# A change to a kernel

A Trainium2 kernel in raw Bass. Each change is traced through the code before it is run; then its result is given, and at the end why.

## The inputs

From the reference program:

~~~python
kernel_name = 'mk_metaformer_d4_conv_nhwc128_r4_5825f9'
~~~

The reference program's inputs, by name, type and shape:

~~~text
x: float32 [32, 16, 16, 32]
L0_conv_w_qkv: float32 [32, 384]
L0_conv_w_out: float32 [128, 32]
L0_conv_b_out: float32 [32]
L0_conv_ln_scale: float32 [32]
L0_ffn_sigma: float32 [16]
L0_ffn_phi: float32 [1024, 16]
L0_ffn_M_u: float32 [4, 3, 32, 32]
L0_ffn_M_phi_plus: float32 [4, 16, 32, 32]
L0_ffn_M_phi_minus: float32 [4, 16, 32, 32]
L0_ffn_log_weights: float32 [4]
L0_ffn_gumbel: float32 [4]
L1_conv_Wa1: float32 [32, 16]
L1_conv_ba1: float32 [16]
L1_conv_Wa2: float32 [32, 16]
L1_conv_ba2: float32 [16]
L1_conv_Wb1: float32 [32, 16]
L1_conv_bb1: float32 [16]
L1_conv_Wb2: float32 [32, 16]
L1_conv_bb2: float32 [16]
L1_conv_ln2_g: float32 [16]
L1_conv_ln2_b: float32 [16]
L1_conv_Wg: float32 [32, 32]
L1_conv_bg: float32 [32]
L1_conv_Wz: float32 [16, 32]
L1_conv_bz: float32 [32]
L1_ffn_W: float32 [32, 32]
L1_ffn_V: float32 [32, 32]
L1_ffn_gamma: float32 [32]
L1_ffn_beta: float32 [32]
L2_conv_W: float32 [9, 32, 32]
L2_ffn_gate_w: float32 [16, 32]
L2_ffn_gate_b: float32 [16]
L2_ffn_weight1: float32 [16, 33, 128]
L2_ffn_weight2: float32 [16, 129, 32]
L3_conv_W: float32 [9, 32, 32]
L3_ffn_W: float32 [32, 32]
L3_ffn_V: float32 [32, 32]
L3_ffn_gamma: float32 [32]
L3_ffn_beta: float32 [32]
~~~

## The kernel

This version passes the check below. Parts that the changes do not touch are left out, as marked.

~~~python
import math
from contextlib import ExitStack
import numpy as np
import concourse.bass as bass
from concourse import mybir
F32 = mybir.dt.float32
I32 = mybir.dt.int32
ALU = mybir.AluOpType
ACT = mybir.ActivationFunctionType
AX = mybir.AxisListType.X
P = 128
B, H, W, C = 32, 16, 16, 32
T = H * W
NQ = P // C
G = B // NQ
NT = T // NQ
CH = 4
BANK = G * T // CH
# ... lines 19 to 22 left out
FRACS = 4
AR = 3
CT = 16
E, HID, TOPK = 16, 128, 8
# ... lines 27 to 33 stand in the diff
FILT_FROM = 5
BUSY_DRAIN = 1
ACT_BD, ACT_BD_FIRST = 3, 2
RES = 8
# ... lines 38 to 45 left out
TRI_ORDER = [2, 3, 0, 1]
DFT_BANKS = [6, 7, 0, 1, 2, 5, 3, 7]
FILTER_ROWS = [(at + to, rows) for at in (0, 64)
               for to, rows in ((0, slice(0, KF)), (KF, slice(64, 64 + AR)), (KF + AR, slice(KF + AR, 64)))]
# ... lines 50 to 53 left out
CONSTS = [("centre", P), ("mean32", P), ("ident", P), ("quarter", P), ("ones", 1), ("par16", 8)]
# ... lines 55 to 57 left out
W_LATE = [("wa", P), ("wb", P), ("wg", P), ("ab_bias", 4 * CT), ("bg", 1), ("wz", 8 * C), ("wz_rows", P), ("g2", 1),
# ... lines 59 to 64 left out
def fourier():
# ... lines 66 to 69 left out
    near = np.concatenate([cos, -inner, inner, middle], axis=1)
    parts = {"near": near, "far": near * np.tile((-1.0) ** np.arange(FREQ), 4),
             "tok": np.concatenate([cos, np.where(first, flip[:, None], -sin)], axis=1),
             "back": np.concatenate([np.where(first[:, None], 1.0, 2.0) * cos.T,
                                     np.where(first[:, None], flip, -2.0 * sin.T)], axis=1) / T}
    return np.concatenate([parts[n] for n, _ in W_FFT], axis=1).astype(np.float32)
def build(nc, force_steps=False, **d):
    x, out = d["x"], d["out"]
    with ExitStack() as ctx:
# ... lines 79 to 85 left out
        xn = sb("xn", [P, G * T])
        xnQ = xn[:, :].rearrange("p (g t) -> p g t", g=G)
# ... lines 88 to 90 left out
        rs = sb("rs", [P, 2, BANK])
# ... lines 92 to 99 left out
        bank = ctx.enter_context(nc.psum_tensor("bank", [P, 8, BANK], F32))
# ... lines 101 to 108 left out
        centre = c_["centre"]
# ... lines 110 to 156 left out
        wz_rows, b2 = c_["wz_rows"][0:CT, :], c_["b2"][0:CT, :]
        bz2 = sb("bz2", [P, 1])
# ... lines 159 to 167 left out
        def S(name):
            if name not in s:
                s[name] = sem(name)
            return s[name]
# ... lines 172 to 177 left out
        def flat(a, j):
            return a[:, j * BANK:(j + 1) * BANK]
        xQf = xQ[:, :, :].rearrange("p g t -> p (g t)")
        xRf = xR[:, :, :].rearrange("p t b -> p (t b)")
        LN_TRI, LN_RNN = 3, 4
        def grid_cols(a, k):
            return a.rearrange("p (n j) -> p n j", j=W)[:, :, 4 * k:4 * k + 4]
        LN_EPS = [LN_CONV, LN_TOK, LN_TOK, LN_CONV, LN_TOK, LN_CONV, LN_TOK, LN_CONV, LN_TOK]
        def ln_at(k):
            return CH * k - (3 if k > 2 else 0)
        def norm_of(i):
            return i // CH if i < ln_at(2) + 1 else (i + 3) // CH
        def var_bank(i):
            return [2, 4, 6, 4, 6, 6, 6, 6, 6][norm_of(i)] + i % 2
        def centre_bank(i):
            k = norm_of(i)
            j = i - ln_at(k)
            return {0: CH + j, 2: CH + j, LN_TRI: TRI_ORDER[j]}.get(k, j)
        def ln_centre(pe, i, src):
            pe.matmul(bank[:, centre_bank(i), :], centre, src, start=True, stop=True).then_inc(S("ln_centred"), 1)
        def ln_spread(pe, i):
            pe.wait_ge(S("ln_squared"), i + 1)
            if i >= 2:
                pe.wait_ge(S("ln_logged"), i - 1)
            pe.matmul(bank[:, var_bank(i), :], mean32, sq[:, i % 2, :], start=True, stop=True)\
                .then_inc(S("ln_var"), 1)
        def ln_pe(pe, k, src, ready, centre_of=ln_centre):
            ready(0)
            centre_of(pe, ln_at(k), src(0))
            for j in range(CH):
# ... lines 208 to 210 left out
                ln_spread(pe, ln_at(k) + j)
        def ln_centre_r(pe, i, src):
            q = i - ln_at(norm_of(i))
            for r in range(NQ):
                last = pe.matmul(bank[C * r:C * r + C, q, :], centre[:, C * q:C * q + C], src[:, :, r:T:NQ],
                                 start=True, stop=True)
            last.then_inc(S("ln_centred"), 1)
        def ln_pe_r(pe, k, src, ready):
# ... lines 219 to 223 left out
            def centre_of(pe, i, s):
                q = i - ln_at(norm_of(i))
                if q >= STRIP_Q:
                    ln_centre(pe, i, strips[:, q - STRIP_Q, :])
# ... lines 228 to 230 left out
        def centre_images(pe, k, j):
            for q in range(STRIP_Q):
                for r in range(NQ):
                    last = pe.matmul(bank[C * r:C * r + C, q, 2 * TC * j:2 * TC * j + 2 * TC],
                                     centre[:, C * q:C * q + C], xQ[:, 2 * j:2 * j + 2, r:T:NQ], start=True, stop=True)
                if j == CH - 1:
                    last.then_inc(S("ln_centred"), 1)
        def ln_pe_images(pe, k):
            def centre_strip(q):
                pe.wait_ge(S("strips"), NQ_STRIPS * R_NORMS.index(k) + q - STRIP_Q + 1)
                ln_centre(pe, ln_at(k) + q, strips[:, q - STRIP_Q, :])
            ln_spread(pe, ln_at(k))
            centre_strip(2)
            ln_spread(pe, ln_at(k) + 1)
            centre_strip(3)
            ln_spread(pe, ln_at(k) + 2)
            ln_spread(pe, ln_at(k) + 3)
# ... lines 248 to 254 left out
        def centre_tok(pe, j):
            for g in (2 * j, 2 * j + 1):
                for h in range(2):
                    at_ = 2 * (g % 2) + h
                    last = pe.matmul(bank[:, j, at_ * P:at_ * P + P], xQ[:, g, HT * h:HT * h + HT], centre,
                                     start=True, stop=True)
            last.then_inc(S("tok_centred"), 1)
        def centre_rows(pe):
            for q in range(NQ):
                for r in range(NQ):
                    last = pe.matmul(bank[C * r:C * r + C, CH, q * P:q * P + P], centre[:, C * q:C * q + C],
                                     xQ[:, :, r:TC:NQ], start=True, stop=True)
            last.then_inc(S("ln_centred"), 1)
        def ln_apply_r(dve, q, i):
            dve.tensor_tensor(xn[:, :].rearrange("p (n q g) -> p q g n", g=G, q=NQ)[:, q], by_batch(bank[:, q, :]),
                              by_batch(rs[:, i % 2, :]), ALU.mult).then_inc(S("ln_applied"), 1)
        def ln_square(act, i):
            act.wait_ge(S("ln_centred"), i + 1)
            if i >= 2:
                act.wait_ge(S("ln_var"), i - 1)
            act.activation(sq[:, i % 2, :], bank[:, centre_bank(i), :], ACT.Square).then_inc(S("ln_squared"), 1)
        def ln_rstd(act, i):
# ... lines 277 to 279 left out
            act.activation(lnv[:, i % 2, :], bank[:, var_bank(i), :], ACT.Ln, bias=LN_EPS[norm_of(i)])\
                .then_inc(S("ln_logged"), 1)
            act.wait_ge(S("ln_logged"), i + 1)
            if i >= 2:
                act.wait_ge(S("ln_applied"), i - 1)
            act.activation(rs[:, i % 2, :], lnv[:, i % 2, :], ACT.Exp, scale=-0.5).then_inc(S("ln_rstd"), 1)
# ... lines 286 to 291 left out
        def ln_dve(dve, k, apply=None):
            for j in range(CH):
                i = ln_at(k) + j
                dve.wait_ge(S("ln_rstd"), i + 1)
                if apply is None:
                    dve.tensor_tensor(flat(xn, j), bank[:, j, :], rs[:, i % 2, :], ALU.mult)\
                        .then_inc(S("ln_applied"), 1)
# ... lines 299 to 324 left out
        a_bd = cut(64 * 8 * 16).rearrange("p (m g i) -> p m g i", m=64, g=8)
        ab_pre = cut(2048)
# ... lines 327 to 332 left out
        b_s = cut(2048).rearrange("p (m h) -> p m h", h=2 * W)
        zc = cut(1024)
        gate = cut(2048)
        zq = ab_pre[:, 0:1024]
# ... lines 337 to 343 stand in the diff
        z_ = cut(G * T).rearrange("p (h r n g) -> p h r n g", h=2, r=RES, g=HALF)
        y_old = cut(PASS * G).rearrange("p (h n g) -> p h n g", h=2, g=HALF)
        moved = cut(2)
        yT = cut(2 * G * PASS).rearrange("p (k g c) -> p k g c", k=2, g=G)
# ... lines 348 to 365 left out
        ln_src = {0: lambda j: chunkQ(xQ, j), LN_RNN: lambda j: grid_cols(xQf, j)}
# ... lines 367 to 381 left out
        FIRST_OUT, LAST_OUT = slice(LAST_RES + 1, RES), slice(0, LAST_RES + 1)
# ... lines 383 to 394 left out
        def load_x(engine, half, qs):
            gs = slice(G // 2 * half, G // 2 * half + G // 2)
# ... lines 397 to 430 left out
        def _(pool):
            n = [0]
            def link(ins):
                n[0] += 1
                ins.then_inc(S("pool_step"), 1)
                pool.wait_ge(S("pool_step"), n[0])
# ... lines 437 to 440 left out
            def q_normalise(u):
                pool.wait_ge(S("q_weight"), u + 1)
                link(pool.tensor_tensor(qn[:, u % QN, :], qe[:, u % 2, :], qn[:, u % QN, :], ALU.mult))
                pool.sem_inc(S("q_norm"), 1)
            pool.wait_ge(S("sig4"), 1)
            link(pool.tensor_scalar(phi_cols[:, 0:T:2], phi_cols[:, 0:T:2], sig4[:, :], None, ALU.mult))
            link(pool.tensor_scalar(phi_cols[:, 1:T:2], phi_cols[:, 1:T:2], odd_sig4[:, :], None, ALU.mult))
            pool.sem_inc(S("phi_cols"), 1)
            for u in range(U):
                q_normalise(u)
                if u < FRACS - 1:
                    pool.wait_ge(S("wm_scaled"), u + 2)
                    m = wm_raw[:, u + 1, :]
                    link(pool.tensor_tensor(m, m, wm_raw[:, u, :], ALU.add))
# ... lines 455 to 460 left out
            def add_states(i):
# ... lines 462 to 464 left out
                with pool.If(by_steps != 0):
                    pool.wait_ge(S("y_final"), i + 1)
                    for r in range(RES):
# ... lines 468 to 474 stand in the diff
            def guess(i):
                for h in range(2):
                    link(pool.memset(y_[:, h, RES - 1, 1:PASS + 1, :], 0.5))
# ... lines 478 to 484 left out
        def _(pe):
            mm = pe.matmul
            def full(ps, lhsT, rhs):
                return mm(ps, lhsT, rhs, start=True, stop=True)
# ... lines 489 to 495 left out
            def centre_x(j):
                pe.wait_ge(S("xq_in"), j + 1)
                ln_centre(pe, j, ln_src[0](j))
            centre_x(0)
            centre_x(1)
            ln_spread(pe, 0)
            centre_x(2)
            ln_spread(pe, 1)
            centre_x(3)
            def filters(m):
# ... lines 506 to 511 left out
                two = [slice(64 * half, 64 * half + 64) for half in range(2)]
# ... lines 513 to 532 left out
            def filter_spectra():
                pe.wait_ge(S("w_fft_in"), 16)
                pe.wait_ge(S("phi_t"), 1)
                mm(bank[:, 4, :], phi_t[:, 0, :], f_far, start=True, stop=False)
                mm(bank[:, 4, :], phi_t[:, 1, :], f_near, start=False, stop=True)
# ... lines 538 to 540 left out
            def attn_proj(u):
                j, q = divmod(u, NQ)
                pe.wait_ge(S("ln_applied"), j + 1)
                if u >= 1:
                    pe.wait_ge(S("k_exp"), u)
                full(bank[:, 0, :], wk[:, q, :], flat(xn, j)).then_inc(S("k_ps"), 1)
                if u == 0:
                    ln_spread(pe, 2)
                    ln_spread(pe, 3)
                    pe.wait_ge(S("ln_logged"), 3)
                    pe.wait_ge(S("wvo"), 1)
            def attn_q_v(u):
# ... lines 553 to 555 left out
                full(bank[:, 2, :], wq[:, q, :], flat(xn, j)).then_inc(S("q_ps"), 1)
# ... lines 557 to 676 left out
            def way_back(y, at, gs, k, ts):
                n = ts.stop - ts.start
                for g in gs:
                    for r in range(2):
                        for q in range(NQ):
                            last = mm(bank[C * q:C * q + C, k, (g - at) * n:(g - at) * n + n], y[:, r, :, NQ * g + q],
                                      f_back[:, r, ts], start=(r == 0), stop=(r == 1))
                last.then_inc(S("back_f"), 1)
            pe.wait_ge(S("ln_applied"), ln_at(2) + 1)
# ... lines 686 to 688 left out
            frequencies(0, slice(0, P), w_fr[0])
            segment(2, 8, 16).then_inc(S("stu_ps"), 1)
            pe.wait_ge(S("y_f"), 4)
            way_back(y_f, 0, range(0, 4), 0, slice(0, HT))
            way_back(y_f, 4, range(4, 8), 1, slice(0, HT))
            pe.wait_ge(S("stu_rows"), 1)
            frequencies(4, slice(0, 2 * C), w_fr[1])
# ... lines 696 to 701 left out
            def centre_tri(p):
                pe.wait_ge(S("x_stu"), max(1, p))
                ln_centre(pe, ln_at(LN_TRI) + p, tokens(xQ, TRI_ORDER[p]))
# ... lines 705 to 707 left out
            way_back(y_f2, 0, range(G), 1, slice(T // 4, T // 2))
            ln_spread(pe, ln_at(LN_TRI))
            centre_tri(2)
            ln_spread(pe, ln_at(LN_TRI) + 1)
            def a_columns(ms):
                for m in ms:
                    pe.wait_ge(S("ln_applied"), ln_at(LN_TRI) + TRI_ORDER.index(m // 4) + 1)
# ... lines 715 to 721 left out
            ln_spread(pe, ln_at(LN_TRI) + 2)
            a_columns(range(12, 16))
            ln_spread(pe, ln_at(LN_TRI) + 3)
            a_columns(range(0, 4))
            keep_busy(BUSY_TRI[0], 6)
# ... lines 727 to 732 left out
            for j in range(CH):
                last = full(bank[:, j, :], wg, flat(xm, j))
            last.then_inc(S("gate_ps"), 1)
            pe.wait_ge(S("b_pre"), 1)
            keep_busy(BUSY_TRI[1], 6)
            pe.wait_ge(S("a_bd"), 2)
            pe.wait_ge(S("b_s"), 1)
            pe.wait_ge(S("b_zero"), 1)
            for m in range(64):
                at, part = m // 8, m % 8 // 2
                last = mm(bank[C * part:C * part + C, 4 + at // 4, (at % 4) * P:(at % 4 + 1) * P], b_s[:, m, :],
                          a_bd[:, m, :, :], start=(m % 2 == 0), stop=(m % 2 == 1))
                if m % 32 == 31:
                    last.then_inc(S("z_cols"), 1)
# ... lines 747 to 763 stand in the diff
                for q in range(NQ):
                    last = full(bank[C * q:C * q + C, jj // 4, (jj % 4) * P:(jj % 4 + 1) * P], wz[:, jj % 8, :],
                                zT[:, (2 * q + jj // 8) * P:(2 * q + jj // 8 + 1) * P])
                if jj % 4 == 3:
                    last.then_inc(S("tri_ps"), 1)
            def wx(i, k, j):
# ... lines 770 to 777 stand in the diff
            centre_cols(2)
            ln_spread(pe, ln_at(LN_RNN) + 1)
            centre_cols(3)
            ln_spread(pe, ln_at(LN_RNN) + 2)
            wx(0, LN_RNN, 0)
            ln_spread(pe, ln_at(LN_RNN) + 3)
            def rnn(i, k):
                for j in range(WX_EARLY[i], CH):
                    wx(i, k, j)
                keep_busy(BUSY_BN[0], 7)
                pe.wait_ge(S("bn_mean_in"), i + 1)
                full(bank[:, 4, 0:1], quarter, mv[:, 0:1]).then_inc(S("bn_mean"), 1)
                keep_busy(BUSY_BN[1], 7)
# ... lines 791 to 795 left out
                def drive(s, h):
                    mm(place(s, h), ident, z_[:, h, s % RES, :, :], start=True, stop=False)
# ... lines 798 to 802 left out
                for s_ in range(STEPS):
                    for h in range(2):
                        if s_ > 0:
                            pe.wait_ge(S(f"step_y{i}{h}"), s_)
                        mm(place(s_, h), rvt[i], before(h, s_ % RES), start=False, stop=True)\
# ... lines 808 to 818 left out
                with pe.If(by_steps != 0):
                    with pe.Fori(0, PASS) as n8:
                        for r in range(RES):
                            mm(bank[:, 6 + r % 2, 0:G], ident, z_[:, :, r, bass.ds(n8, 1), :], start=True, stop=False)
                            pe.wait_ge(S(f"y_step{i}"), n8 * RES + (r + 1))
                            y_at = y_[:, :, RES - 1, bass.ds(n8, 1), :] if r == 0 else y_[:, :, r - 1, bass.ds(n8 + 1, 1), :]
                            mm(bank[:, 6 + r % 2, 0:G], rvt[i], y_at, start=False, stop=True).then_inc(S(f"v_step{i}"), 1)
                    if i == 1:
                        pe.wait_ge(S("y_step1"), T + 1)
                        for r in range(RES):
                            if r >= 1:
                                pe.wait_ge(S("rows_again"), r)
                            for g in range(G):
                                to = bank[0:PASS, 4 + g // HALF, (g % HALF) * P:(g % HALF + 1) * P]
                                mm(to, y_[:, g // HALF, r, 1:PASS + 1, g % HALF], ident, start=True, stop=False)
                                last = mm(to, xQ[:, g, r:T:RES], ident, start=False, stop=True)
# ... lines 835 to 837 left out
            def scan(i, k):
# ... lines 839 to 845 left out
                keep_busy(BUSY_SCAN, 4)
# ... lines 847 to 853 left out
                def centre_next(j):
                    pe.wait_ge(S("x_back"), CH * i + j + 1)
                    ln_centre(pe, ln_at(k + 1) + j, tokens(xQ, j))
                for h in range(1, H):
                    pe.wait_ge(S("row_done"), H * i + h)
                    for w in range(3):
                        last = mm(bank[:, 4 + h % 2, 0:P], band[i][:, w, :], carry[:, h - 1, w:w + 4, :],
# ... lines 861 to 884 left out
            def experts():
                pe.wait_ge(S("ln_applied"), ln_at(7))
# ... lines 887 to 892 left out
                pe.wait_ge(S("ln_applied"), ln_at(7))
# ... lines 894 to 944 left out
        def _(act):
            n = [0]
            def link(ins):
                n[0] += 1
                ins.then_inc(S("act_step"), 1)
                act.wait_ge(S("act_step"), n[0])
            def lnexp():
                act.preload_act_table_set("natural_log_exp_and_others")
# ... lines 953 to 978 left out
            def a_k(u):
# ... lines 980 to 982 left out
                for g in range(2):
                    last = act.activation(kE[:, u % 2, g * T:(g + 1) * T], bank[:, 0, g * T:(g + 1) * T], ACT.Exp,
                                          bias=nkm[:, 2 * u + g:2 * u + g + 1],
                                          accum_out=kz[:, 2 * u + g:2 * u + g + 1])
                last.then_inc(S("k_exp"), 1)
            def a_v(u):
# ... lines 989 to 991 left out
                act.activation(vo[:, u % 2, :], bank[:, 1, :], ACT.Copy).then_inc(S("v_sb"), 1)
            def a_q(u):
# ... lines 994 to 996 left out
                act.activation(qe[:, u % 2, :], qb[:, u % 2, :], ACT.Exp).then_inc(S("q_exp"), 1)
            def a_kn(u):
# ... lines 999 to 1001 left out
                act.activation(kN[:, u % 2, :], bank[:, 3, :], ACT.Copy).then_inc(S("k_rows"), 1)
            def a_y(j):
                act.wait_ge(S("attn_ps"), j + 1)
                act.activation(flat(yb, j), bank[:, 7, :], ACT.Identity, bias=bout).then_inc(S("attn_y"), 1)
# ... lines 1006 to 1014 left out
            for i in range(U + 3):
# ... lines 1016 to 1026 left out
                if i == FILT_FROM - 2:
                    act.wait_ge(S("phi_t_ps"), 1)
                    act.activation(phi_t, bank[:, 4, 0:T].rearrange("p (k n) -> p k n", k=2), ACT.Copy).then_inc(S("phi_t"), 1)
# ... lines 1030 to 1049 left out
            def tok_square(j):
# ... lines 1051 to 1053 left out
                act.activation(sq_t[:, j % 2, :], bank[:, j, :], ACT.Square).then_inc(S("tok_squared"), 1)
            def tok_rstd(j):
                act.wait_ge(S("tok_sum"), j + 1)
                js = slice(16 * j, 16 * j + 16)
                link(act.activation(tst[:, 1, js], tst[:, 0, js], ACT.Ln, bias=LN_TOK, scale=1.0 / C))
                act.activation(tst[:, 2, js], tst[:, 1, js], ACT.Exp, scale=-0.5).then_inc(S("tok_rstd"), 1)
            def keep_spectrum(g):
                act.wait_ge(S("x_f_ps"), g + 1)
                act.activation(x_f[:, g, :, :], bank[:, DFT_BANKS[g], :].rearrange("p (q f) -> p q f", q=NQ), ACT.Copy).then_inc(S("x_f_act"), 1)
# ... lines 1063 to 1082 left out
            act.activation(r_stu, bank[:, 6, :], ACT.Copy).then_inc(S("stu_rows"), 1)
            tri = ln_at(LN_TRI)
# ... lines 1085 to 1097 left out
            def blocks_of_a(gs):
                for g in gs:
                    ins = act.activation(a_bd[:, :, g, :], a_s.rearrange("p (m i) -> p m i", i=16), ACT.Copy,
                                         scale=par16[:, g:g + 1])
# ... lines 1102 to 1106 left out
            for par in range(2):
                last = act.activation(b_s[:, par::2, W * par:W * par + W],
                                      b_in[:, :].rearrange("p (h m) -> p m h", h=16)[:, par::2, :], ACT.Sigmoid)
            last.then_inc(S("b_s"), 1)
# ... lines 1111 to 1127 stand in the diff
                link(act.activation(rst[:, 5:6], bank[:, 5, 0:1], ACT.Ln, bias=LN_TOK))
                act.activation(rst[:, 6:7], rst[:, 5:6], ACT.Exp, scale=-0.5).then_inc(S("bn_rstd"), 1)
                sigmoids()
                for s_ in range(STEPS):
# ... lines 1132 to 1142 left out
                with act.If(by_steps != 0):
# ... lines 1144 to 1152 left out
                    if i == 1:
                        act.wait_ge(S("stored"), 16 * NQ)
                        for r in range(RES):
                            act.wait_ge(S("sums_again"), r + 1)
                            for h in range(2):
                                for q in range(NQ):
                                    last = act.activation(
                                        xN[C * q:C * q + C, HALF * h:HALF * h + HALF, r, :],
                                        bank[0:PASS, 4 + h, :].rearrange("p (g m) -> p g m", g=HALF)[:, :, C * q:C * q + C],
                                        ACT.Copy)
# ... lines 1163 to 1173 left out
            lnexp()
            ln_act(act, 5)
            ln_rows(6)
            def expert_exp(j):
                act.wait_ge(S("moe_max"), j // 2 + 1)
                act.activation(ex[:, j, :], bank[:, 4 + j // 2, (j % 2) * T:(j % 2 + 1) * T], ACT.Exp,
                               bias=mo[:, 52 + j:53 + j], accum_out=mo[:, 4 + j:5 + j]).then_inc(S("moe_exp"), 1)
            def expert_share(j):
                act.wait_ge(S("moe_exp"), j + 1)
                act.wait_ge(S("moe_sum"), j + 1)
                act.activation(ex[:, j, :], ex[:, j, :], ACT.Copy, scale=mo[:, 8 + j:9 + j]).then_inc(S("moe_share"), 1)
# ... lines 1185 to 1193 left out
            act.activation(xtok.rearrange("p g h n -> p (g h n)"), bank[:, 0:4, :].rearrange("p k n -> p (k n)"), ACT.Copy).then_inc(S("xtok"), 1)
            act.wait_ge(S("pmt_ps"), 1)
            act.activation(pmt[:, 0:2].rearrange("p j h n -> p (j h n)"), bank[:, 6, :], ACT.Copy).then_inc(S("pmt"), 1)
            act.preload_act_table_set("gelu_and_others")
            act.wait_ge(S("pool_ps"), 1)
            for q in range(2):
                for par in range(2):
                    last = act.activation(pooled_to(q, par), pooled_of(q, par), ACT.Copy)
# ... lines 1202 to 1211 left out
        def _(dve):
            n = [0]
            def link(ins):
                n[0] += 1
                ins.then_inc(S("dve_step"), 1)
                dve.wait_ge(S("dve_step"), n[0])
# ... lines 1218 to 1223 left out
            def apply_x(j):
                dve.wait_ge(S("ln_rstd"), j + 1)
                dve.tensor_tensor(flat(xn, j), bank[:, centre_bank(j), :], rs[:, j % 2, :], ALU.mult)\
                    .then_inc(S("ln_applied"), 1)
# ... lines 1228 to 1232 left out
            def fraction_weights():
# ... lines 1234 to 1243 left out
                dve.tensor_tensor(fw[:, 7, :], fw[:, 6, :], fw[:, 3, :], ALU.add).then_inc(S("fw_done"), 1)
            apply_x(0)
            def v_k(u):
                dve.wait_ge(S("k_ps"), u + 1)
                dve.tensor_reduce(out=nkm[:, 2 * u:2 * u + 2],
                                  in_=bank[:, 0, :].rearrange("p (g t) -> p g t", g=2),
                                  axis=AX, op=ALU.max, negate=True).then_inc(S("k_max"), 1)
            def v_q(u):
                dve.wait_ge(S("q_ps"), u + 1)
                link(dve.tensor_reduce(out=qm[:, u % 2, :], in_=bank[:, 2, :].rearrange("p (k r) -> p k r", r=32),
                                       axis=AX, op=ALU.max, negate=True, apply_transpose=True))
# ... lines 1255 to 1258 left out
                dve.tensor_tensor(qb[:, u % 2, :], bank[:, 2, :], qb[:, u % 2, :], ALU.add).then_inc(S("q_shift"), 1)
            def v_qw(u):
                dve.wait_ge(S("q_exp"), u + 1)
                link(dve.tensor_reduce(out=qz[:, u % 2, :], in_=qe[:, u % 2, :].rearrange("p (k r) -> p k r", r=32),
                                       axis=AX, op=ALU.add, apply_transpose=True))
# ... lines 1264 to 1269 left out
            def v_ctx(u):
# ... lines 1271 to 1275 left out
                dve.tensor_tensor(cwt[:, u % (2 * NQ), :, :], bank[:, 6, 0:2 * C].rearrange("p (g c) -> p g c", g=2), rz,
                                  ALU.mult).then_inc(S("ctx_sb"), 1)
# ... lines 1278 to 1294 left out
            def attn_apply(j, i):
                dve.tensor_tensor(flat(xn, j), bank[:, j, :], rs[:, i % 2, :], ALU.mult).then_inc(S("ln_applied"), 1)
                dve.wait_ge(S("ln_applied"), i + 1)
                dve.scalar_tensor_tensor(out=flat(xQf, j), in0=flat(xn, j), scalar=lnsc,
                                         in1=flat(xQf, j), op0=ALU.mult, op1=ALU.add).then_inc(S("x_attn"), 1)
            def tok_sum(j):
                dve.wait_ge(S("tok_squared"), j + 1)
                dve.tensor_reduce(out=tst[:, 0, 16 * j:16 * j + 16], in_=sq_t[:, j % 2, :].rearrange("p (m c) -> p m c", c=C),
                                  axis=AX, op=ALU.add).then_inc(S("tok_sum"), 1)
            def tok_apply(j):
                dve.wait_ge(S("tok_rstd"), j + 1)
                r_ = tst[:, 2, 16 * j:16 * j + 16].rearrange("p (m o) -> p m o", o=1).to_broadcast([P, 16, C])
                dve.tensor_tensor(x_tok[:, 2 * j:2 * j + 2, :, :].rearrange("p g h (q c) -> p (g h q) c", c=C),
                                  bank[:, j, :].rearrange("p (m c) -> p m c", c=C), r_, ALU.mult).then_inc(S("x_tok"), 1)
# ... lines 1309 to 1311 left out
            def rows_apply():
                i = ln_at(2)
                dve.wait_ge(S("ln_rstd"), i + 1)
                dve.tensor_tensor(xn[:, 0:BANK].rearrange("p (n q g) -> p q g n", q=NQ, g=G),
                                  bank[:, CH, :].rearrange("p (q g n) -> p q g n", q=NQ, g=G),
                                  rs[:, i % 2, :].rearrange("p (q g n) -> p q g n", q=NQ, g=G), ALU.mult)\
                    .then_inc(S("ln_applied"), 1)
# ... lines 1319 to 1332 left out
            def turn_products(i, y):
                dve.wait_ge(S("y_f_ps"), i + 1)
                y_in = bank[:, 4 * i:4 * i + 4, :].rearrange("p k n -> p (k n)").rearrange("p (n r e) -> p r e n", r=2, e=C)
                for k in range(4):
                    es = slice(C // 2 * (k % 2), C // 2 * (k % 2) + C // 2)
                    dve.transpose(y[:, k // 2, es, :], y_in[:, k // 2, es, :]).then_inc(S("y_f"), 1)
            turn_products(0, y_f)
            for half in range(2):
                dve.wait_ge(S("back_f"), half + 1)
                late = xQ[:, 4 * half:4 * half + 4, HT:T]
                last = dve.tensor_tensor(late, bank[:, half, :].rearrange("p (g t) -> p g t", g=4), late, ALU.add)
# ... lines 1344 to 1347 left out
            dve.tensor_tensor(x0, bank[:, 0, :].rearrange("p (r n g) -> p g n r", r=NQ, g=G), x0, ALU.add)\
                .then_inc(S("x_stu"), 1)
            dve.wait_ge(S("back_f"), 3)
            dve.tensor_tensor(tokens(xQ, 1), by_batch(bank[:, 1, :]), tokens(xQ, 1), ALU.add).then_inc(S("x_stu"), 1)
            def twice(j, i):
                h4 = xnH[:, 4 * j:4 * j + 4, :, :].rearrange("p h g w -> p g h w")
                for out_ in (xm.rearrange("p (w g h) -> p g h w", w=W, g=G)[:, :, 4 * j:4 * j + 4, :], h4):
                    last = dve.tensor_tensor(out_, bank[:, j, :].rearrange("p (g h w) -> p g h w", g=G, w=W),
                                             rs[:, i % 2, :].rearrange("p (g h w) -> p g h w", g=G, w=W), ALU.mult)
                last.then_inc(S("ln_applied"), 1)
            def normalise(p):
                dve.wait_ge(S("ln_rstd"), ln_at(LN_TRI) + p + 1)
                twice(TRI_ORDER[p], ln_at(LN_TRI) + p)
# ... lines 1361 to 1363 left out
            pre4 = ab_pre.rearrange("p (m n) -> p m n", n=2 * CT)
            def add_ab_bias(k, half):
                dve.wait_ge(S("ab_ps"), 2 * k + (half if k else 1 - half) + 1)
                first = 4 * k + 2 * half
                return dve.tensor_tensor(pre4[:, 32 * half:32 * half + 32, :],
                                         bank[:, first:first + 2, :].rearrange("p k (m n) -> p (k m) n", n=2 * CT),
                                         ab_bias[:, k:k + 1, :].to_broadcast([P, 32, 2 * CT]), ALU.add)
# ... lines 1371 to 1373 left out
            for k in range(2):
# ... lines 1375 to 1380 left out
                dve.tensor_tensor((b_in if k else a_in).rearrange("p (m c) -> p m c", c=CT), pre4[:, :, 0:CT], pre4[:, :, CT:2 * CT],
                                  ALU.mult).then_inc(S(["a_in", "b_in"][k]), 1)
            dve.wait_ge(S("a_s"), 1)
            for g in range(ACT_BD, 8):
# ... lines 1385 to 1415 stand in the diff
                dve.wait_ge(S("ln_rstd"), n + 1)
                dve.tensor_tensor(flat(xn, k), bank[:, k, :], rs[:, n % 2, :], ALU.mult).then_inc(S("ln_applied"), 1)
            for k in range(4):
                add_triangle(k)
            def statistics(i, j):
                dve.wait_ge(S("wx_ps"), CH * i + j + 1)
                link(dve.bn_stats(out=bst[:, j, :], in_=bank[:, j, :]))
            normalise_cols(0)
            normalise_cols(1)
            statistics(0, 0)
            normalise_cols(2)
            statistics(0, 1)
            normalise_cols(3)
            def rnn(i, k):
                for j in range([2, 1][i], CH):
                    statistics(i, j)
                dve.bn_aggr(out=mv[:, :], in_=bst[:, :, :]).then_inc(S("bn_mean_in"), 1)
                dve.wait_ge(S("bn_mean_in"), i + 1)
                dve.wait_ge(S("bn_mean"), i + 1)
                link(dve.tensor_tensor(rst[:, 1:2], mv[:, 0:1], bank[:, 4, 0:1], ALU.subtract))
                dve.scalar_tensor_tensor(out=rst[:, 2:3], in0=rst[:, 1:2], scalar=rst[:, 1:2], in1=mv[:, 1:2],
                                         op0=ALU.mult, op1=ALU.add).then_inc(S("bn_var_in"), 1)
                link(dve.tensor_copy(rst[:, 0:1], bank[:, 4, 0:1]))
                dve.wait_ge(S("bn_rstd"), i + 1)
                link(dve.tensor_tensor(rst[:, 7:8], rst[:, 6:7], rgam[i], ALU.mult))
                link(dve.scalar_tensor_tensor(out=rst[:, 9:10], in0=rst[:, 7:8], scalar=rst[:, 0:1], in1=rbet[i],
                                              op0=ALU.mult, op1=ALU.subtract))
                for r in range(RES):
                    for h in range(2):
                        if i == 0:
                            wx_r = bank[:, r // 4:CH:2, :].rearrange("p k (g n w) -> p n k g w", g=G, w=4)[:, :, :, HALF * h:HALF * h + HALF, r % 4]
                            z_r = z_[:, h, r, :, :].rearrange("p (n k) g -> p n k g", k=2)
                        else:
                            wx_r = bank[:, 0:CH, :].rearrange("p k (g n r) -> p k n g r", g=G, r=RES)[:, :, :, HALF * h:HALF * h + HALF, r]
# ... lines 1450 to 1455 stand in the diff
                def add_rows(r):
                    for h in range(2):
                        last = dve.transpose(yT[:, r % 2, HALF * h:HALF * h + HALF, :],
                                             y_[:, h, r, 1:PASS + 1, :].rearrange("p n g -> p g n"))
                    link(last)
                    dve.tensor_tensor(xN[:, :, r, :], xN[:, :, r, :], yT[:, r % 2, :, :], ALU.add).then_inc(S("x_early"), 1)
                def add_state(r):
                    if i == 0:
                        dve.tensor_tensor(*state_sum(i, r), ALU.add).then_inc(S("x_early"), 1)
# ... lines 1465 to 1476 left out
                link(dve.tensor_reduce(out=moved[:, 0:1], in_=y_old.rearrange("p h n g -> p (h n g)"), axis=AX, op=ALU.max,
# ... lines 1478 to 1486 left out
            def scan(i, k):
# ... lines 1488 to 1494 left out
                dve.wait_ge(S("ln_applied"), ln_at(k + 1))
                dve.tensor_copy(carry[:, 0, 1:5, :], xn[:, 0:P].rearrange("p (w b) -> p w b", b=B)).then_inc(S("row_done"), 1)
                def add_back(j):
                    dve.wait_ge(S("back_ps"), CH * i + j + 1)
                    xo, xi = (tokens(a, j).rearrange("p g (n r) -> p g n r", r=NQ) for a in (xQ, [xsQ, xQ][i]))
                    dve.tensor_tensor(xo, bank[:, j, :].rearrange("p (r n g) -> p g n r", r=NQ, g=G), xi, ALU.add)\
                        .then_inc(S("x_back"), 1)
                def normalise(j):
                    n = ln_at(k + 1) + j
                    dve.wait_ge(S("ln_rstd"), n + 1)
                    dve.tensor_tensor([tokens(xmQ, j), by_batch(flat(xm, j))][i], by_batch(bank[:, j, :]),
                                      by_batch(rs[:, n % 2, :]), ALU.mult)\
                        .then_inc(S("ln_applied"), 1)
                for h in range(1, H):
                    dve.wait_ge(S("row_ps"), (H - 1) * i + h)
                    dve.scalar_tensor_tensor(out=carry[:, h, 1:5, :],
                                             in0=bank[:, 4 + h % 2, 0:P].rearrange("p (w b) -> p w b", b=B), scalar=0.0,
                                             in1=xn[:, h * P:(h + 1) * P].rearrange("p (w b) -> p w b", b=B),
                                             op0=ALU.max, op1=ALU.add).then_inc(S("row_done"), 1)
# ... lines 1514 to 1523 left out
            def experts():
                for half in range(2):
                    two = slice(2 * half, 2 * half + 2)
                    dve.wait_ge(S("gate_l"), half + 1)
                    link(dve.tensor_reduce(out=mo[:, two], in_=bank[:, 4 + half, :].rearrange("p (j t) -> p j t", j=2),
                                           axis=AX, op=ALU.max, negate=True))
                    dve.scalar_tensor_tensor(out=mo[:, 52 + 2 * half:54 + 2 * half], in0=mo[:, two], scalar=gb,
                                             in1=gb.to_broadcast([P, 2]), op0=ALU.subtract, op1=ALU.add)\
# ... lines 1532 to 1565 left out
                for half in range(2):
                    js = slice(2 * half, 2 * half + 2)
                    dve.tensor_tensor(moD[:, js, :, :],
                                      moB[:, js, :].rearrange("p j (m o) -> p j m o", m=1).to_broadcast([P, 2, 8, C]),
                                      par16.rearrange("p (j m o) -> p j m o", j=1, o=1).to_broadcast([P, 2, 8, C]),
                                      ALU.mult).then_inc(S("eo_bd"), 1)
                for j in range(CH):
                    dve.wait_ge(S("moe_ps"), j + 1)
                    dve.tensor_tensor(flat(xQf, j), flat(xQf, j), bank[:, 4 + j, :], ALU.add).then_inc(S("x_moe"), 1)
# ... lines 1575 to 1660 left out
~~~

## The check

Each version is built for the chip and then run in the instruction-level simulator with its race detector on. The run must end, and the outputs must be finite and agree with the reference within bounds. A version can fail by a data race, a semaphore race, a deadlock, NaN or inf, wrong values, a read of memory that it has not written, or a refusal by the build. The simulator fills memory that was never written with NaN and refuses most reads of bytes that still belong to an earlier tile. The race detector takes semaphore waits and drains, with what follows from them, as order. Queue order serves between TensorE's matmuls and transposes, except in the row-tile case below; on another engine it does not order a compute instruction's write after an earlier compute instruction's read, whatever the distance. It also counts as data races, when nothing orders them, two engines on one PSUM bank and 32-partition quadrant, reads included; two matmuls from different row tiles of one tiling mode into one bank and quadrant; and two Pool instructions in which different Q7 cores both read or both write the same 16 partitions, the cores being counted from each operand's start partition. A wait on an engine's compute instruction covers its earlier compute instructions. Most reads of SBUF or PSUM bytes last written under another tensor's name are refused, padding included.

## Change 1, to the kernel above

~~~diff
--- before.py
+++ after.py
@@ -27,7 +27,7 @@
 TAPS = 9
 LN_CONV, LN_TOK = 1e-6, 1e-5
 BUSY = {2: 2, 3: 6, 4: 1, 5: 1, 7: 0}
-BUSY_ATTN, BUSY_TRI, BUSY_SCAN, BUSY_LOGITS = 4, (2, 2, 6, 1), 3, 2
+BUSY_ATTN, BUSY_TRI, BUSY_SCAN, BUSY_LOGITS = 4, (2, 2, 3, 1), 3, 2
 BUSY_ROW, BUSY_START, BUSY_BACK = 1, 3, 1
 BUSY_EXPERTS = (3, 1, 1, 3)
 WX_EARLY = [1, 2]
@@ -337,7 +337,7 @@
         zn = ab_pre[:, 1024:2048]
         z_cols = zn
         zT = a_bd.rearrange("p m g i -> p (m g i)")[:, 0:1024]
-        upd = a_bd.rearrange("p m g i -> p (m g i)")[:, 2048:4096]
+        upd = ab_pre
         zst = cut(4 * 64).rearrange("p (k n) -> p k n", k=4)
         at[0] = 0
         y_ = cut(G * RES * (PASS + 1)).rearrange("p (h r n g) -> p h r n g", h=2, r=RES, g=HALF)
@@ -468,7 +468,7 @@
                         pool.tensor_tensor(*state_sum(i, r), ALU.add).then_inc(S(f"x_again{i}"), 1)
                         pool.wait_ge(S(f"x_again{i}"), r + 1)
                 pool.sem_inc(S("x_rnn0"), 1)
-            pool.wait_ge(S("x_tri"), CH)
+            pool.wait_ge(S("tri_upd"), CH)
             link(pool.memset(carry[:, :, 0, :], 0.0))
             link(pool.memset(carry[:, :, 5, :], 0.0))
             pool.sem_inc(S("edges"), 1)
@@ -747,17 +747,19 @@
             for m in range(8):
                 pe.wait_ge(S("z_cols_sb"), m // 4 + 1)
                 last = pe.transpose(bank[:, 4 + m // 4, (m % 4) * P:(m % 4 + 1) * P], z_cols[:, m * P:(m + 1) * P], ident)
-            last.then_inc(S("z_ps"), 1)
+                if m % 4 == 3:
+                    last.then_inc(S("z_ps"), 1)
             full(bank[:, 6, 0:1], wz_rows, b2).then_inc(S("bz_ps"), 1)
             keep_busy(BUSY_TRI[2], 7)
-            pe.wait_ge(S("z_n"), 1)
             pe.wait_ge(S("bz2"), 1)
             for m in range(8):
+                pe.wait_ge(S("z_n"), m // 4 + 1)
                 last = pe.transpose(bank[:, 6 + m // 4, (m % 4) * P:(m % 4 + 1) * P], zn[:, m * P:(m + 1) * P],
                                     ident)
-            last.then_inc(S("z_tr"), 1)
+                if m % 4 == 3:
+                    last.then_inc(S("z_tr"), 1)
             keep_busy(BUSY_TRI[3], 4)
-            pe.wait_ge(S("z_t"), 1)
+            pe.wait_ge(S("z_t"), 2)
             pe.wait_ge(S("wz_g"), 1)
             pe.wait_ge(S("gate"), 1)
             for jj in range(16):
@@ -770,8 +772,12 @@
                 pe.wait_ge(S("ln_applied"), ln_at(k) + j + 1)
                 full(bank[:, j, :], rwt[i], flat([xn, xm][i], j)).then_inc(S("wx_ps"), 1)
             def centre_cols(k):
-                pe.wait_ge(S("x_tri"), k + 1)
-                ln_centre(pe, ln_at(LN_RNN) + k, ln_src[LN_RNN](k))
+                i = ln_at(LN_RNN) + k
+                if k > 0:
+                    pe.wait_ge(S("tri_upd"), k)
+                mm(bank[:, centre_bank(i), :], centre, ln_src[LN_RNN](k), start=True, stop=False)
+                pe.wait_ge(S("tri_upd"), k + 1)
+                mm(bank[:, centre_bank(i), :], centre, flat(upd, k), start=False, stop=True).then_inc(S("ln_centred"), 1)
             centre_cols(0)
             centre_cols(1)
             ln_spread(pe, ln_at(LN_RNN))
@@ -1111,17 +1117,22 @@
             blocks_of_a(range(ACT_BD_FIRST, ACT_BD)).then_inc(S("a_bd"), 1)
             act.wait_ge(S("gate_ps"), 1)
             act.activation(gate[:, :], bank[:, 0:4, :], ACT.Sigmoid, bias=bg).then_inc(S("gate"), 1)
-            lnexp()
             for k in range(2):
                 act.wait_ge(S("z_cols"), k + 1)
                 act.activation(flat(z_cols, k), bank[:, 4 + k, :], ACT.Copy).then_inc(S("z_cols_sb"), 1)
-            act.wait_ge(S("z_c"), 1)
-            act.activation(zq[:, :], zc[:, :], ACT.Square).then_inc(S("z_sq"), 1)
-            act.wait_ge(S("z_var"), 1)
-            link(act.activation(zst[:, 2, :], zst[:, 1, :], ACT.Ln, bias=LN_TOK, scale=1.0 / CT))
-            act.activation(zst[:, 3, :], zst[:, 2, :], ACT.Exp, scale=-0.5).then_inc(S("z_rstd"), 1)
-            act.wait_ge(S("z_tr"), 1)
-            act.activation(zT[:, :], bank[:, 6:8, :], ACT.Copy).then_inc(S("z_t"), 1)
+                if k == 0:
+                    lnexp()
+            for k in range(2):
+                act.wait_ge(S("z_c"), k + 1)
+                act.activation(flat(zq, k), flat(zc, k), ACT.Square).then_inc(S("z_sq"), 1)
+            for k in range(2):
+                act.wait_ge(S("z_var"), k + 1)
+                of_half = slice(32 * k, 32 * k + 32)
+                link(act.activation(zst[:, 2, of_half], zst[:, 1, of_half], ACT.Ln, bias=LN_TOK, scale=1.0 / CT))
+                act.activation(zst[:, 3, of_half], zst[:, 2, of_half], ACT.Exp, scale=-0.5).then_inc(S("z_rstd"), 1)
+            for k in range(2):
+                act.wait_ge(S("z_tr"), k + 1)
+                act.activation(flat(zT, k), bank[:, 6 + k, :], ACT.Copy).then_inc(S("z_t"), 1)
             ln_act(act, LN_RNN)
             def rnn(i, k):
                 act.wait_ge(S("bn_var"), i + 1)
@@ -1385,31 +1396,42 @@
                 last = dve.tensor_scalar(a_bd[:, :, g, :], a_s.rearrange("p (m i) -> p m i", i=16),
                                          par16[:, g:g + 1], None, ALU.mult)
             last.then_inc(S("a_bd"), 1)
-            dve.wait_ge(S("z_ps"), 1)
-            zp = bank[:, 4:6, :].rearrange("p k n -> p (k n)").rearrange("p (q c j) -> p q j c", q=NQ, c=CT)
-            z4 = [a.rearrange("p (q j c) -> p q j c", q=NQ, j=16) for a in (zc, zq, zn)]
-            link(dve.tensor_reduce(out=zst[:, 0, :], in_=zp, axis=AX, op=ALU.add))
-            link(dve.tensor_scalar(zst[:, 0, :], zst[:, 0, :], -1.0 / CT, None, ALU.mult))
-            zm = zst[:, 0, :].rearrange("p (q j o) -> p q j o", q=NQ, o=1).to_broadcast([P, NQ, 16, CT])
-            dve.tensor_tensor(z4[0], zp, zm, ALU.add).then_inc(S("z_c"), 1)
+            def by_row(a):
+                return a.rearrange("p (q c j) -> p q j c", q=2, c=CT)
+            def of_rows(a):
+                return a.rearrange("p (q j c) -> p q j c", q=2, c=CT)
+            def spread_rows(a, k):
+                return a[:, 32 * k:32 * k + 32].rearrange("p (q j o) -> p q j o", q=2, o=1).to_broadcast([P, 2, 16, CT])
+            for k in range(2):
+                dve.wait_ge(S("z_ps"), k + 1)
+                zs = zst[:, 0, 32 * k:32 * k + 32]
+                link(dve.tensor_reduce(out=zs, in_=by_row(bank[:, 4 + k, :]), axis=AX, op=ALU.add))
+                link(dve.tensor_scalar(zs, zs, -1.0 / CT, None, ALU.mult))
+                dve.tensor_tensor(of_rows(flat(zc, k)), by_row(bank[:, 4 + k, :]), spread_rows(zst[:, 0, :], k), ALU.add)\
+                    .then_inc(S("z_c"), 1)
             dve.wait_ge(S("bz_ps"), 1)
             dve.tensor_tensor(bz2[:, :], bank[:, 6, 0:1], bz, ALU.add).then_inc(S("bz2"), 1)
+            for k in range(2):
+                dve.wait_ge(S("z_sq"), k + 1)
+                dve.tensor_reduce(out=zst[:, 1, 32 * k:32 * k + 32], in_=of_rows(flat(zq, k)), axis=AX, op=ALU.add)\
+                    .then_inc(S("z_var"), 1)
             dve.tensor_scalar(wz[:, :, :], wz[:, :, :], g2, None, ALU.mult).then_inc(S("wz_g"), 1)
-            dve.wait_ge(S("z_sq"), 1)
-            dve.tensor_reduce(out=zst[:, 1, :], in_=z4[1], axis=AX, op=ALU.add).then_inc(S("z_var"), 1)
-            dve.wait_ge(S("z_rstd"), 1)
-            zr = zst[:, 3, :].rearrange("p (m o) -> p m o", o=1).to_broadcast([P, 64, CT])
-            dve.wait_ge(S("z_c"), 1)
-            dve.tensor_tensor(zn.rearrange("p (m c) -> p m c", c=CT), zc.rearrange("p (m c) -> p m c", c=CT), zr,
-                              ALU.mult).then_inc(S("z_n"), 1)
+            for k in range(2):
+                dve.wait_ge(S("z_rstd"), k + 1)
+                dve.wait_ge(S("z_c"), k + 1)
+                dve.tensor_tensor(of_rows(flat(zn, k)), of_rows(flat(zc, k)), spread_rows(zst[:, 3, :], k), ALU.mult)\
+                    .then_inc(S("z_n"), 1)
             dve.wait_ge(S("gate"), 1)
             dve.wait_ge(S("bz2"), 1)
             def add_triangle(k):
                 dve.wait_ge(S("tri_ps"), k + 1)
+                dve.scalar_tensor_tensor(out=flat(upd, k).rearrange("p (n j) -> p n j", j=4),
+                                         in0=bank[:, k, :].rearrange("p (j n) -> p n j", j=4), scalar=bz2[:, :],
+                                         in1=flat(gate, k).rearrange("p (j n) -> p n j", j=4),
+                                         op0=ALU.add, op1=ALU.mult).then_inc(S("tri_upd"), 1)
+            def add_update(k):
                 xc = grid_cols(xQf, k)
-                link(dve.scalar_tensor_tensor(out=flat(upd, k), in0=bank[:, k, :], scalar=bz2[:, :], in1=flat(gate, k),
-                                              op0=ALU.add, op1=ALU.mult))
-                dve.tensor_tensor(xc, xc, flat(upd, k).rearrange("p (j n) -> p n j", j=4), ALU.add)\
+                dve.tensor_tensor(xc, xc, flat(upd, k).rearrange("p (n j) -> p n j", j=4), ALU.add)\
                     .then_inc(S("x_tri"), 1)
             def normalise_cols(k):
                 n = ln_at(LN_RNN) + k
@@ -1450,6 +1472,10 @@
                             z_r = z_[:, h, r, :, :].rearrange("p (k n) g -> p k n g", k=CH)
                         last = dve.tensor_scalar(z_r, wx_r, rst[:, 7:8], rst[:, 9:10], ALU.mult, ALU.subtract)
                     last.then_inc(S("z_in"), 1)
+                if i == 0:
+                    for kk in range(CH):
+                        add_update(kk)
+                    dve.wait_ge(S("x_tri"), CH)
                 if i == 1:
                     for g in range(G):
                         link(dve.transpose(xN[:, g, :, :], xQ[:, g, :].rearrange("p (r k) -> p k r", k=RES)))
~~~

### Trace

1. Hunks in diff order.
   - `BUSY_TRI[2]` goes from 6 to 3: fewer filler matmuls on bank 7.
   - `upd` moves from `a_bd` columns 2048:4096 to all of `ab_pre`, which also holds `zq` (0:1024) and `zn`/`z_cols` (1024:2048).
   - Pool waits on `tri_upd` instead of `x_tri` before the `carry` memsets.
   - PE: `z_ps` and `z_tr` now count per half (banks 4/5 and 6/7). The `z_n` wait is per half, and `z_t` is awaited at 2.
   - PE: `centre_cols` becomes two accumulating matmuls, of `xQ` and of `upd`, with waits on `tri_upd`.
   - ACT: Square, Ln/Exp and the `zT` copy go by halves, and `lnexp()` moves after the first copy.
   - DVE: the small norm goes by halves. `add_triangle` only writes `upd`; a new `add_update` adds it to `xQ`.
   - DVE `rnn`: four `add_update` calls after `z_in`, then `dve.wait_ge(S("x_tri"), CH)`.

2. `BUSY_TRI[2]`. `keep_busy(BUSY_TRI[2], 7)` only fills bank 7 earlier on PE than the transposes that overwrite it. A smaller count removes work and no wait.

3. `upd = ab_pre`: may the DVE write of `upd` land on `zq` or `zn` still in use? For k=0,1 the write covers `zq`. Its readers are the two `z_var` reduces; ACT waits `z_var` 2, then does Ln/Exp, then the `zT` copy giving `z_t` 2; PE waits `z_t` 2 before the 16 `jj` steps; DVE waits `tri_ps` k+1. For k=2,3 the write covers `zn`, read by PE transposes that precede `z_tr` 2, hence `z_t` 2, hence `tri_ps`. Both overlaps are closed by that chain.

4. Half norm, first half. PE transposes m=0..3 into bank 4 after `z_cols_sb` 1, and m=3 raises `z_ps` to 1. DVE reduces bank 4 while PE writes bank 5, a different bank. `z_n` half 0 overwrites `ab_pre` 1024:1536, which is `flat(z_cols, 0)`, read by m=0..3. The path `z_ps` 1, `z_c` 1, `z_sq` 1, `z_var` 1, `z_rstd` 1 stands before that write. Second half: `flat(z_cols, 1)` is read by m=4..7, closed by `z_ps` 2 along the same path. Sound.

5. Banks 6 and 7. `bz_ps` puts one column in bank 6, DVE reads it for `bz2`, and PE waits `bz2` 1 before transposing m=0 into bank 6. Transposes m=4..7 go to bank 7 while ACT copies bank 6 after `z_tr` 1. `keep_busy(BUSY_TRI[3], 4)` writes bank 4 only after PE has waited `z_n` 2, which follows both `z_c` instructions on DVE, the last readers of bank 4. Closed.

6. `zT` sits in `a_bd` 0:1024. ACT writes it after `z_tr` 1; the 64 matmuls reading `a_bd` precede those transposes on PE. The new `zst` slices are 32k:32k+32, k=0,1, which is all 64 columns. DVE links the reduce and scaling, and ACT links the Ln before the Exp. `lnexp()` lies after the sigmoid and before Square, and only a Copy follows in between. No fault here.

7. Layout of the update. `add_triangle` reads `bank[:, k, :]` and `gate` as `p (j n) -> p n j` and writes `upd` in (n j). `grid_cols(xQf, k)` is [P, 128, 4] in the same n, j order, so `flat(upd, k)` of 512 columns lines up with it. The algebra, centre·x + centre·upd, is right.

8. `centre_cols`, bank numbers. `ln_at(4)` = 16 − 3 = 13. For i = 13, `norm_of` gives (13+3)//4 = 4, and j = 0. The table in `centre_bank` has keys 0, 2 and 3, so `.get(4, 0)` gives 0. For i = 14, 15, 16 it gives 1, 2, 3. `normalise_cols` agrees, reading `bank[:, k, :]`. The triangle results are written to `bank[C * q:C * q + C, jj // 4, ...]`: banks 0 to 3 as well.

9. Is the triangle result in bank k read before the centring overwrites it? The reader is `add_triangle(k)`: `dve.wait_ge(S("tri_ps"), k + 1)`, then `in0=bank[:, k, :]`, then `tri_upd` k+1.
   - k=0: PE ends the `jj` loop. With `if k > 0` false it issues `mm(bank[:, 0, :], centre, ..., start=True, stop=False)` with no wait. Only the second matmul waits for `tri_upd` 1.
   - k=1: PE waits `tri_upd` 1, which says bank 0 was read, and writes bank 1, whose reader raises `tri_upd` 2.
   - k=3: PE waits `tri_upd` 3 and writes bank 3, whose reader raises 4.
   
   In each trip the first matmul's wait is one short of that bank's reader.

10. Does another wait cover it? For k=0 PE's latest waits before the `jj` loop are `z_t` 2, `wz_g` 1 and `gate` 1. All are raised before `add_triangle(0)` can run, since that needs `tri_ps` 1 from the loop itself. The removed `pe.wait_ge(S("x_tri"), k + 1)` was the line covering the read. The later wait on `tri_upd` k+1 comes after the overwriting matmul and cannot hold it back.

11. Consequence. TensorE write and VectorE read of one bank on all four quadrants stand unordered. The Trainium skill's PSUM page says such a pair must be guarded by semaphore per bank and quadrant, since the hardware does not arbitrate. At k=1..3 the wait on `tri_upd` k says nothing of DVE's read of bank k.

12. `add_update` in `rnn(0)`. It writes `xQ` after `z_in`; PE's centring reads of `xQ` precede `ln_centred`, on which the normalisation DVE has already waited depends. `dve.wait_ge(S("x_tri"), CH)` then covers DVE's own later reads. Other readers of `xQ`, and where `carry` lies, are in lines left out, so the Pool wait's change is not decided here.

13. Weighing. The halves of the norm and the `upd` overlap are ordered. The first matmul of `centre_cols(k)` against `add_triangle(k)`'s read of bank k is unordered for all four k on every schedule. Overwritten triangle values could also give wrong numbers, but the race detector should meet the unordered accesses first. The forecast is a data race.

Verdict before the run: it fails with a data race (chance of passing: 4 in 100).

### Result

The version failed with a data race.

~~~text
PsumBankConflict: PSUM bank conflict (core 0): PE WRITE(bank) and the earlier DVE READ(bank) both use PSUM bank 0, partitions 0-31, and nothing orders them: the earlier instruction is DVE instruction #234 and engine PE is only synchronized with DVE instructions through #233.
Prior Instruction I-4968 : DVE TensorScalarPtr wait:S[tri_ps]>=1 out=[dt.float32@arena_set+8192:[[28512, 128], [1, 512]]] in=[dt.float32@bank_set:[[4096, 128], [1, 128], [128, 4]], dt.float32@bz2_set:[[1, 128], [1, 1]], dt.float32@arena_set+18432:[[28512, 128], [1, 128], [128, 4]]] op0=AluOpType.add reverse0=False op1=AluOpType.mult reverse1=False apply_transpose=False is_tensor_scalar_addr=False is_scalar_tensor_tensor=True is_tensor_tensor_scan=False negate_second_output=False  update:S[tri_upd]++1
Current Instruction I-2046 :  PE Matmult out=[dt.float32@bank_set:[[4096, 128], [1, 512]]] in=[dt.float32@xQ_set:[[2048, 128], [16, 128], [1, 4]], dt.float32@sb_consts_set:[[521, 128], [1, 128]]] start_tensor_calc=True stop_tensor_calc=False tile_size=(128, 128) tile_position=(0, 0) 
~~~

## Trying a fix

Step 9 found it: DVE #234 is `add_triangle(0)` reading bank 0, PE I-2046 the first `centre_cols(0)` matmul; PE is synchronized through #233 only. Every k is one short. The repair needs `tri_upd` k+1 before the opening matmul, keeping the two-matmul sum and deferred `add_update`.

~~~diff
--- before.py
+++ after.py
@@ -774,8 +774,6 @@
             def centre_cols(k):
                 i = ln_at(LN_RNN) + k
-                if k > 0:
-                    pe.wait_ge(S("tri_upd"), k)
+                pe.wait_ge(S("tri_upd"), k + 1)
                 mm(bank[:, centre_bank(i), :], centre, ln_src[LN_RNN](k), start=True, stop=False)
-                pe.wait_ge(S("tri_upd"), k + 1)
                 mm(bank[:, centre_bank(i), :], centre, flat(upd, k), start=False, stop=True).then_inc(S("ln_centred"), 1)
             centre_cols(0)
~~~

The wait now precedes both matmuls, so `add_triangle(k)` has read bank k and written `upd` before either runs. All four DVE updates stand ahead of `normalise_cols(0)` and need only `tri_ps`, so no waiting cycle arises. The remaining risk is a fault the race hid: unprinted readers of `xQ` after the deferred `add_update`, or the placement of `carry` against `upd`. The printed chains look closed, so passing is likely. Chance of passing: 83 in 100.

The patched version passed the check.

The run confirms that the race is gone and that none it hid shows in the check; the patched version was not run on a chip. The patch cures the fault. It gives up the early start of the `xQ` matmul, but keeps the accumulated sum and deferred `add_update`. "need only `tri_ps`" omits `gate` and `bz2`, also awaited by DVE. Early matmuls would need free banks through `centre_bank`, with `normalise_cols` following.

## Why change 1 failed

The Trainium skill's PSUM page decides it: the hardware does not arbitrate two engines on one bank and quadrant, so a semaphore must order them. Before the change `pe.wait_ge(S("x_tri"), k + 1)`, on a count raised after the bank's reader, stood ahead of each write. An overlap on a chip raises an error and can spoil data; whether each pair overlaps in time was not run.

The trace in hindsight. The forecast was right. Step 9 decided it, and step 10 showed that no earlier wait covers the read. Step 5 is wrong in one detail: of the two `z_c` instructions the first reads bank 4 and the second reads bank 5, though the ordering it draws holds. The failing run reports only the k=0 pair; k=1..3 rest on the code, where the `ln_spread` calls between the trips add no later `tri_upd` order. Step 12 left the Pool wait open because of omitted lines; the patched version keeps that wait and passes, which settles it for the check. Step 2 took `keep_busy` unseen.

To carry over. When a matmul is split so that its first part starts before a wait, check who still reads the PSUM bank that the first part overwrites; a wait that stands only before the second part comes too late for that reader, unless an earlier wait covers it.
